# A change to a kernel

A Trainium2 kernel in raw Bass. Each change is traced through the code before it is run; then its result is given, and at the end why.

## The inputs

From the reference program:

~~~python
kernel_name = 'mk_recurrent_d2_jaxref_r8_7d2e1e'
~~~

The reference program's inputs, by name, type and shape:

~~~text
L0_attn_Z: float32 [8, 512, 128]
L0_attn_in_proj_w: float32 [512, 128]
L0_attn_conv_w: float32 [256, 4]
L0_attn_conv_b: float32 [256]
L0_attn_x_proj_w: float32 [40, 256]
L0_attn_dt_proj_w: float32 [256, 8]
L0_attn_dt_proj_b: float32 [256]
L0_attn_A_log: float32 [256, 16]
L0_attn_D: float32 [256]
L0_attn_out_proj_w: float32 [128, 256]
L0_attn_mlp_w1: float32 [512, 128]
L0_attn_mlp_b1: float32 [512]
L0_attn_mlp_w2: float32 [128, 512]
L0_attn_mlp_b2: float32 [128]
L0_attn_norm1_w: float32 [128]
L0_ffn_Wg: float32 [128, 24]
L0_ffn_W1: float32 [24, 128, 512]
L0_ffn_b1: float32 [24, 512]
L0_ffn_W2: float32 [24, 512, 128]
L0_ffn_b2: float32 [24, 128]
L0_ffn_ln_hid_w: float32 [4, 512]
L0_ffn_ln_hid_b: float32 [4, 512]
L0_ffn_ln_out_w: float32 [128]
L0_ffn_ln_out_b: float32 [128]
L1_attn_gamma: float32 [128]
L1_attn_w_qkv: float32 [3072, 128]
L1_attn_w_out: float32 [128, 1024]
L1_ffn_wg: float32 [128, 128]
L1_ffn_we: float32 [128, 128, 128]
~~~

## The kernel

This version passes the check below. Parts that the changes do not touch are left out, as marked.

~~~python
from contextlib import ExitStack
import numpy as np
import concourse.bass as bass
from concourse import mybir
F32 = mybir.dt.float32
BF16 = mybir.dt.bfloat16
U32 = mybir.dt.uint32
ALU = mybir.AluOpType
ACT = mybir.ActivationFunctionType
AX_X = mybir.AxisListType.X
P = 128
B, L, D = 8, 512, 128
# ... lines 13 to 15 left out
DI, DS, DTR, KC = 256, 16, 8, 4
# ... lines 17 to 25 left out
        self.eng, self.sem, self.n = eng, sem, 0
# ... lines 27 to 38 left out
    def sem(self, name):
        return self.ctx.enter_context(self.nc.semaphore(f"{self.tag}_{name}"))
# ... lines 41 to 55 left out
def layernorm_stage(nc, src_dram, xn_dram, x_rows, xn_rows, xnT, ident, tag, loads):
    G = 4
    steps = NT // G
    with ExitStack() as ctx:
# ... lines 60 to 91 left out
        def _(dve):
# ... lines 93 to 95 left out
            for g in range(steps + 1):
                if g < steps:
# ... lines 98 to 106 left out
                    v.tensor_scalar(rstd[:, t], mv[:, t, 1], 1e-5, None, ALU.add).then_inc(var_ready, 1)
# ... lines 108 to 125 left out
        def _(act):
            for g in range(steps + 2):
# ... lines 128 to 131 left out
                if 1 <= g <= steps:
                    act.wait_ge(scale_ready, g)
                    for n in range((g - 1) * G, g * G):
                        ins = nc.scalar.activation(xn_rows[:, n, :], x_rows[:, n, :], ACT.Identity,
                                                   scale=rstd[:, n:n + 1], bias=nm[:, n:n + 1])
                    ins.then_inc(normed, 1)
                if g >= 2:
                    act.wait_ge(turned, g - 1)
                    nc.scalar.activation(xnT[:, g - 2, KC - 1:PAD], pt[:, (g - 2) % 4, :],
                                         ACT.Copy).then_inc(evacuated, 1)
def mamba_input_stage(nc, w, xnT, xT, z, beside):
    with ExitStack() as ctx:
# ... lines 144 to 147 left out
        folded = s.sem("folded")
        product = s.sem("product")
        activated = s.sem("activated")
        block = ctx.enter_context(nc.Block())
        @block.vector
        def _(dve):
            for k in range(KC):
                nc.vector.tensor_tensor(taps[:, k, :], w["in_T"][:, 0:DI], w["conv_rows"][:, k, :],
                                        ALU.mult).then_inc(folded, 1)
            for _ in beside.vector(dve):
                pass
        def tensor_steps(pe):
            yield
            pe.wait_ge(folded, KC)
            for n in range(B * 4):
                b, e = divmod(n, 4)
                if n >= 3:
                    pe.wait_ge(activated, n - 2)
                if e < HALF:
                    for k in range(KC):
                        last = nc.tensor.matmul(pj[:, n % 3, :], taps[:, k, e * P:(e + 1) * P],
                                                xnT[:, b, k:k + L], start=(k == 0), stop=(k == KC - 1))
                else:
                    for k in range(2):
                        at = KC - 1 + (2 * (e - HALF) + k) * P
                        last = nc.tensor.matmul(pj[:, n % 3, k * DI:(k + 1) * DI], xnT[:, b, at:at + P],
                                                w["in_T"][:, DI:2 * DI], start=True, stop=True)
                last.then_inc(product, 1)
                yield
        def scalar_steps(act):
            yield
            for n in range(B * 4):
                b, e = divmod(n, 4)
                act.wait_ge(product, n + 1)
                if e < HALF:
                    nc.scalar.activation(xT[:, e, b * L:(b + 1) * L], pj[:, n % 3, :], ACT.Silu,
                                         bias=w["conv_b"][:, e:e + 1]).then_inc(activated, 1)
                else:
                    t = b * TB + 2 * (e - HALF)
                    nc.scalar.activation(z[:, t:t + 2, :].rearrange("p a b -> p (a b)"), pj[:, n % 3, :],
                                         ACT.Silu).then_inc(activated, 1)
                yield
        @block.tensor
        def _(pe):
            side_by_side(tensor_steps(pe), beside.tensor(pe))
        @block.scalar
        def _(act):
            side_by_side(scalar_steps(act), beside.scalar(act))
def side_by_side(main, beside):
    for _ in main:
        next(beside, None)
    for _ in beside:
        pass
PE_SLOTS, ACT_SLOTS, DVE_SLOTS = 4, 2, 2
def scan_stage(nc, w, xT, z, spare, beside):
    PAIRS = DS // 2
    STEPS = B * PAIRS
    RS = 4
    with ExitStack() as ctx:
        s = Scope(nc, ctx, "sc")
        negA = spare.sb("negA", [P, 2, DS])
        bc3 = s.sb("bc3", [96, 2, L], BF16)
        diagD = spare.sb("diagD", [P, HALF, P])
        dtr = s.sb("dtr", [DTR, L])
        dt = s.sb("dt", [P, 2, 2, L])
        u = s.sb("u", [P, 2, 2, L])
        lost = spare.sb("lost", [P, L])
        logs = s.sb("logs", [P, 2, L])
        rest = logs[0:96, 0, :]
        mid = logs[0:96, 1, :].bitcast(BF16)[:, 0:L]
        dA = s.sb("dA", [P, 4, 2, L])
        st = s.sb("st", [P, RS, 2, L])
        p_b = s.ps("p_b", [P, L])
        p_c = s.ps("p_c", [P, 2, L])
        p_y = s.ps("p_y", [P, TB, DI])
        p_x = s.ps("p_x", [P, L])
        chain = s.sem("chain")
        a_chain = s.sem("a_chain")
        exp_A = s.sem("exp_A")
        neg_A = s.sem("neg_A")
# ... lines 228 to 233 stand in the diff
        mag_read = s.sem("mag_read")
        ln_ready = s.sem("ln_ready")
        dt_done = s.sem("dt_done")
        u_ready = s.sem("u_ready")
        b_ready = s.sem("b_ready")
        b_used = s.sem("b_used")
        c_ready = s.sem("c_ready")
        hc_ready = s.sem("hc_ready")
        hc_used = s.sem("hc_used")
        decay_ready = s.sem("decay_ready")
        scanned = s.sem("scanned")
        diag_D = s.sem("diag_D")
        gated = s.sem("gated")
        y_turned = s.sem("y_turned")
        yT_ready = s.sem("yT_ready")
        block = ctx.enter_context(nc.Block())
        def scalar_steps(act):
            link = Chain(act, a_chain)
            def copy_dt_rank(b):
                act.wait_ge(xp_ready, b + 1)
# ... lines 254 to 259 stand in the diff
                act.wait_ge(bc_done, b + 1)
                if n:
                    act.wait_ge(u_ready, n)
                nc.scalar.activation(dt[:, b % 2, h, :], p_x[:, :], ACT.Relu, bias=w["dt_b"][:, h:h + 1])
# ... lines 264 to 269 stand in the diff
                nc.scalar.activation(xT[:, h, b * L:(b + 1) * L], p_x[:, :], ACT.Copy).then_inc(yT_ready, 1)
# ... lines 271 to 276 stand in the diff
            act.wait_ge(neg_A, 1)
            def decays(i, h):
                b, q = divmod(i, PAIRS)
                m = 2 * i + h
                if q == 0:
                    act.wait_ge(dt_done, 2 * b + h + 1)
                if m >= 4:
                    act.wait_ge(scanned, m - 3)
                for j in range(2):
                    ins = nc.scalar.activation(dA[:, m % 4, j, 1:L], dt[:, b % 2, h, 1:L], ACT.Exp,
                                               scale=negA[:, h, 2 * q + j:2 * q + j + 1])
                ins.then_inc(decay_ready, 1)
            decays(0, 0)
            decays(0, 1)
            copy_dt_rank(1)
            for i in range(STEPS):
# ... lines 293 to 298 stand in the diff
                yield
# ... lines 300 to 306 stand in the diff
                if b and q in (5, 6):
                    take_yT(b - 1, q - 5)
                if b + 2 < B and q == 7:
                    copy_dt_rank(b + 2)
            for h in range(HALF):
                take_yT(B - 1, h)
        def tensor_steps(pe):
            def x_project(b):
                if b:
                    pe.wait_ge(mag_read, 2 * b)
                if b >= 3:
                    pe.wait_ge(yT_ready, 2 * (b - 2))
                for h in range(HALF):
                    ins = nc.tensor.matmul(p_x[0:96 + DTR, :], w["xproj_T"][:, h, :], xT[:, h, b * L:(b + 1) * L],
                                           start=(h == 0), stop=(h == 1))
                ins.then_inc(xp_ready, 1)
            def dt_project(b, h):
                n = 2 * b + h
                pe.wait_ge(dr_copied, b + 1)
                if h == 0:
                    pe.wait_ge(bc_read, b + 1)
                else:
                    pe.wait_ge(mag_read, n)
                nc.tensor.matmul(p_x[:, :], w["dt_T"][:, h * P:(h + 1) * P], dtr[:, :],
                                 start=True, stop=True).then_inc(dt_product, 1)
            def broadcast_b(i, j):
                b, q = divmod(i, PAIRS)
                if q == 0 and j == 0:
                    pe.wait_ge(bc_done, b + 1)
                if i or j:
                    pe.wait_ge(b_used, 2 * i + j)
                n = 2 * q + j
                nc.tensor.matmul(p_b[:, :], w["sel"][:, n * P:(n + 1) * P], bc3[:, b % 2, :], start=True,
                                 stop=True).then_inc(b_ready, 1)
            def broadcast_c(i):
                b, q = divmod(i, PAIRS)
                if i:
                    pe.wait_ge(hc_ready, 2 * i)
                for j in range(2):
                    n = DS + 2 * q + j
                    ins = nc.tensor.matmul(p_c[:, j, :], w["sel"][:, n * P:(n + 1) * P], bc3[:, b % 2, :],
                                           start=True, stop=True)
                ins.then_inc(c_ready, 1)
            def start_y(b):
                if b:
                    pe.wait_ge(gated, b)
                else:
                    pe.wait_ge(diag_D, 1)
                for t in range(TB):
                    for h in range(HALF):
                        nc.tensor.matmul(p_y[:, t, h * P:(h + 1) * P], xT[:, h, b * L + t * P:b * L + (t + 1) * P],
                                         diagD[:, h, :], start=(t % 2 == 0 and h == 0), stop=False)
            def sum_states(i, h):
                b, q = divmod(i, PAIRS)
                if q == 0 and h == 0:
                    start_y(b)
                pe.wait_ge(hc_ready, 2 * i + h + 1)
                for j in range(2):
                    for t in range(TB):
                        ins = nc.tensor.matmul(p_y[:, t, h * P:(h + 1) * P],
                                               st[:, (2 * i + h) % RS, j, t * P:(t + 1) * P], w["ident"],
                                               is_transpose=True, start=False,
                                               stop=(q == PAIRS - 1 and h == 1 and j == 1 and t % 2 == 1))
                ins.then_inc(hc_used, 1)
            def turn_y(b, h):
                pe.wait_ge(gated, b + 1)
                if h:
                    pe.wait_ge(yT_ready, 2 * b + 1)
                else:
                    pe.wait_ge(mag_read, 2 * min(b + 3, B))
                    if b:
                        pe.wait_ge(yT_ready, 2 * b)
                for t in range(TB):
                    ins = nc.tensor.transpose(p_x[:, t * P:(t + 1) * P], z[:, b * TB + t, h * P:(h + 1) * P],
                                              w["ident"])
                ins.then_inc(y_turned, 1)
            x_project(0)
            dt_project(0, 0)
            dt_project(0, 1)
            x_project(1)
            broadcast_b(0, 0)
            for i in range(STEPS):
                b, q = divmod(i, PAIRS)
                broadcast_b(i, 1)
                if b + 1 < B:
                    if q == 1:
                        dt_project(b + 1, 0)
                    if q == 3:
                        dt_project(b + 1, 1)
                if b and q in (5, 6):
                    turn_y(b - 1, q - 5)
                if b + 2 < B and q == 7:
                    x_project(b + 2)
                yield
                if i + 1 < STEPS:
                    broadcast_b(i + 1, 0)
                if i:
                    sum_states(i - 1, 0)
                broadcast_c(i)
                yield
                if i:
                    sum_states(i - 1, 1)
                yield
                yield
                if i % 2:
                    yield
            sum_states(STEPS - 1, 0)
            sum_states(STEPS - 1, 1)
            for h in range(HALF):
                turn_y(B - 1, h)
        def vector_steps(dve):
            link = Chain(dve, chain)
            dve.wait_ge(exp_A, 1)
            nc.vector.tensor_scalar(negA[:, :, :], negA[:, :, :], -1.0, None, ALU.mult).then_inc(neg_A, 1)
            nc.vector.memset(dA[:, :, :, 0:1], 0.0).then_inc(cleared, 1)
# ... lines 422 to 445 stand in the diff
                                        ALU.mult).then_inc(u_ready, 1)
            def gate(b):
                dve.wait_ge(hc_used, 2 * PAIRS * (b + 1))
                t = slice(b * TB, (b + 1) * TB)
                nc.vector.tensor_tensor(z[:, t, :], p_y[:, :, :], z[:, t, :], ALU.mult).then_inc(gated, 1)
            def times_b(i, j):
                b, q = divmod(i, PAIRS)
                dve.wait_ge(b_ready, 2 * i + j + 1)
                if q == 0 and j == 0:
                    dve.wait_ge(u_ready, 2 * b + 2)
                m = 2 * i
                if m >= RS and j == 0:
                    dve.wait_ge(hc_used, m - RS + 2)
                nc.vector.tensor_tensor(st[:, m % RS:m % RS + 2, j, :], u[:, b % 2, :, :],
                                        p_b[:, :].unsqueeze(1).broadcast_to([P, HALF, L]),
                                        ALU.mult).then_inc(b_used, 1)
            def times_c(i, h):
                m = 2 * i + h
                dve.wait_ge(c_ready, i + 1)
# ... lines 465 to 471 stand in the diff
                b, q = divmod(i, PAIRS)
                times_b(i, 0)
                if i:
                    times_c(i - 1, 0)
                if q == 1 and b:
                    gate(b - 1)
                times_b(i, 1)
                if i:
                    times_c(i - 1, 1)
                yield
                dve.wait_ge(b_used, 2 * i + 2)
                for h in range(HALF):
                    m = 2 * i + h
                    dve.wait_ge(decay_ready, m + 1)
                    nc.vector.tensor_tensor_scan(st[:, m % RS, :, :].rearrange("p a b -> p (a b)"),
                                                 dA[:, m % 4, :, :].rearrange("p a b -> p (a b)"),
                                                 st[:, m % RS, :, :].rearrange("p a b -> p (a b)"),
# ... lines 489 to 495 stand in the diff
                if i % 4 == 3:
                    yield
            times_c(STEPS - 1, 0)
            times_c(STEPS - 1, 1)
            gate(B - 1)
        @block.scalar
        def _(act):
            side_by_side(scalar_steps(act), beside.scalar(act))
        @block.tensor
        def _(pe):
            side_by_side(tensor_steps(pe), beside.tensor(pe))
        @block.gpsimd
        def _(pool):
            for _ in beside.pool(pool):
                pass
        @block.vector
        def _(dve):
            side_by_side(vector_steps(dve), beside.vector(dve))
        @block.sync
        def _(sp):
            beside.sync(sp)
def mamba_output_stage(nc, w, yT, xn_rows, s_rows, beside):
    with ExitStack() as ctx:
        s = Scope(nc, ctx, "mo")
        z = s.sb("z", [P, NT, D])
        zT = s.sb("zT", [P, 2, L])
        hT = s.sb("hT", [P, 2, FC, L])
        sq = s.sb("sq", [P, TB, D])
        acc = s.sb("acc", [P, NT])
        eps = s.sb("eps", [P, 1])
        root = s.sb("root", [P, NT])
        p_o = s.ps("p_o", [P, L])
        p_t = s.ps("p_t", [P, 2, L])
        p_h = s.ps("p_h", [P, 3, L])
        p_m = s.ps("p_m", [P, L])
        chain = s.sem("chain")
        projected = s.sem("projected")
        o_used = s.sem("o_used")
        a_chain = s.sem("a_chain")
        eps_set = s.sem("eps_set")
        root_ready = s.sem("root_ready")
        z_ready = s.sem("z_ready")
        z_turned = s.sem("z_turned")
        zT_ready = s.sem("zT_ready")
        h_product = s.sem("h_product")
        h_ready = s.sem("h_ready")
        m_product = s.sem("m_product")
        m_used = s.sem("m_used")
        s_ready = s.sem("s_ready")
        beside.s_ready = s_ready
        block = ctx.enter_context(nc.Block())
        def tensor_steps(pe):
            pe.wait_ge(beside.weights_in, 16 * len(beside.weights))
            for b in range(B):
                if b:
                    pe.wait_ge(o_used, b)
                for j in range(TB):
                    for h in range(HALF):
                        ins = nc.tensor.matmul(p_o[:, j * D:(j + 1) * D], yT[:, h, b * L + j * P:b * L + (j + 1) * P],
                                               w["out_T"][:, h, :], start=(h == 0), stop=(h == 1))
                ins.then_inc(projected, 1)
                yield
            yield
            def hidden(b):
                pe.wait_ge(z_ready, b + 1)
                if b >= 2:
                    pe.wait_ge(zT_ready, b - 1)
                for j in range(TB):
                    ins = nc.tensor.transpose(p_t[:, b % 2, j * P:(j + 1) * P], z[:, b * TB + j, :], w["ident"])
                ins.then_inc(z_turned, 1)
                pe.wait_ge(zT_ready, b + 1)
                for f in range(FC):
                    n = FC * b + f
                    if n >= 3:
                        pe.wait_ge(h_ready, n - 2)
                    nc.tensor.matmul(p_h[:, n % 3, :], w["w1_T"][:, f * P:(f + 1) * P], zT[:, b % 2, :],
                                     start=True, stop=True).then_inc(h_product, 1)
            hidden(0)
            for b in range(B):
                if b + 1 < B:
# ... lines 576 to 585 left out
        def scalar_steps(act):
# ... lines 587 to 593 left out
            def roots(t):
                nc.scalar.activation(root[:, t], acc[:, t], ACT.Sqrt, scale=1.0 / D,
                                     bias=eps[:, 0:1]).then_inc(root_ready, 1)
# ... lines 597 to 602 left out
            for b in range(B):
# ... lines 604 to 606 left out
                nc.scalar.activation(zT[:, b % 2, :], p_t[:, b % 2, :], ACT.Copy).then_inc(zT_ready, 1)
                for f in range(FC):
# ... lines 609 to 612 left out
                    nc.scalar.activation(hT[:, b % 2, f, :], p_h[:, n % 3, :], ACT.Gelu,
                                         bias=w["b1"][:, f:f + 1]).then_inc(h_ready, 1)
# ... lines 615 to 622 left out
        def vector_steps(dve):
# ... lines 624 to 639 left out
            for b in range(B + 1):
                if b < B:
# ... lines 642 to 644 left out
                    nc.vector.tensor_tensor(z[:, t, :], rows(p_o), xn_rows[:, t, :], ALU.add).then_inc(o_used, 1)
# ... lines 646 to 651 left out
            for b in range(B):
                t = slice(b * TB, (b + 1) * TB)
                link(nc.vector.tensor_tensor(s_rows[:, t, :], z[:, t, :],
                                             w["b2"][:, :].unsqueeze(1).broadcast_to([P, TB, D]), ALU.add))
                dve.wait_ge(m_product, b + 1)
                nc.vector.tensor_tensor(s_rows[:, t, :], rows(p_m), s_rows[:, t, :], ALU.add).then_inc(m_used, 1)
# ... lines 658 to 689 left out
def routing_programs(nc, ctx, w, r, xnT, wg, cfg, tag, scratch):
# ... lines 691 to 715 left out
    S = scratch.sb("S", [P, NT])
# ... lines 717 to 788 left out
    def scalar(act):
        yield from [None] * gaps[3]
        act.wait_ge(shifted, 1)
        for t in range(NT):
            nc.scalar.activation(ex[:, t, :], lg[:, t, :], ACT.Exp, bias=nmx[:, t:t + 1],
# ... lines 794 to 796 left out
        if r.GT is not None:
            for b in range(B):
                act.wait_ge(g_turned, b + 1)
                nc.scalar.activation(gate_rows(r.GT, b * TB, TB), p_l[0:E, b % 2, :], ACT.Copy).then_inc(g_copied, 1)
    def vector(dve):
        link = Chain(dve, chain)
# ... lines 803 to 814 left out
        v.tensor_tensor(d21[:, :], mx[:, :, 1], mx[:, :, 0], ALU.subtract)
# ... lines 816 to 822 left out
        for i in range(steps):
            for k in range(2):
                ins = v.tensor_tensor(acc[k][:, i + 1, :], acc[k][:, i, :],
                                      m[k][:, i * groups:(i + 1) * groups, :].rearrange("p a b -> p (a b)"), ALU.add)
# ... lines 827 to 837 left out
        for k in range(2):
# ... lines 839 to 845 left out
            link(v.tensor_reduce(loc[:, k, :], ex[:, :, :], AX_X, ALU.add))
        link(v.tensor_scalar(valid[:, :, :], loc[:, :, :], float(C), None, ALU.is_lt))
        if split:
            link(v.scalar_tensor_tensor(out=lo[:, :, :], in0=lo_e[:, :, :], scalar=float(C), in1=loc[:, :, :],
                                        op0=ALU.mult, op1=ALU.add))
            link(v.tensor_tensor(lo[:, :, :], lo[:, :, :], valid[:, :, :], ALU.mult))
            link(v.tensor_scalar(rows[:, :, :], valid[:, :, :], -1000.0, 1000.0, ALU.mult, ALU.add))
            link(v.tensor_tensor(lo[:, :, :], lo[:, :, :], rows[:, :, :], ALU.add))
# ... lines 854 to 863 left out
        link(v.scalar_tensor_tensor(out=rows[:, :, :], in0=idx[:, :, :], scalar=float(row), in1=loc[:, :, :],
                                    op0=ALU.mult, op1=ALU.add))
        link(v.tensor_tensor(rows[:, :, :], rows[:, :, :], valid[:, :, :], ALU.mult))
        if groups > 1:
            for k in range(2):
                ins = v.tensor_tensor(rows[:, k, :].rearrange("p (a b) -> p a b", b=groups),
                                      rows[:, k, :].rearrange("p (a b) -> p a b", b=groups),
                                      w["group_base"][:, 0:groups].unsqueeze(1).broadcast_to([P, steps, groups]),
                                      ALU.add)
# ... lines 873 to 876 left out
        link(v.tensor_tensor(den[:, :], g[:, 0, :], g[:, 1, :], ALU.add))
# ... lines 878 to 886 left out
        link(v.tensor_tensor(tabf[:, :, :], tabf[:, :, :], pt[:, :, 1, :], ALU.add))
        link(v.tensor_copy(r.tab[:, :, :], tabf[:, :, :]))
        if r.GT is not None:
            link(v.tensor_tensor(ex[:, :, :], m[0][:, :, :], bcast(r.wk[:, 0, :], E), ALU.mult))
            link(v.tensor_tensor(lg[:, :, :], m[1][:, :, :], bcast(r.wk[:, 1, :], E), ALU.mult))
            v.tensor_tensor(ex[:, :, :], ex[:, :, :], lg[:, :, :], ALU.add).then_inc(g_ready, 1)
        yield
    return Programs(tensor, scalar, vector)
class Moe0Experts:
# ... lines 896 to 984 left out
    def pool(self, pool):
# ... lines 986 to 1005 left out
        def weigh(u):
# ... lines 1007 to 1012 left out
            nc.gpsimd.tensor_tensor(ro, ro, self.w["ln_b"][:, g, :], ALU.add).then_inc(self.weighted, 1)
# ... lines 1014 to 1116 left out
    def scalar(self, act):
        nc, bank, ro = self.nc, self.bank, self.ro
        def copy_turned(e):
            act.wait_ge(self.piece_made, 5 * e + 1)
            nc.scalar.activation(self.xgT[:, e % 2, :], bank[:, 5 * e % 2, 0:HG * CP], ACT.Copy).then_inc(
                self.piece_read, 1)
        copy_turned(0)
        for e in range(E0):
            if e >= 2:
                act.wait_ge(self.stored1[e % 2], 16 * (e // 2))
            for h in range(HG):
                k = 5 * e + 1 + h
                act.wait_ge(self.piece_made, k + 1)
                nc.scalar.activation(self.out1[:, e % 2, h, :], bank[0:CP, k % 2, :], ACT.Copy).then_inc(
# ... lines 1131 to 1136 left out
        def diagonals(t):
            if t < NT:
                if t >= 2:
                    act.wait_ge(self.biased, t - 1)
                for k in range(2):
                    ins = nc.scalar.activation(self.diag[:, t % 2, k, :], self.w["ident"], ACT.Copy,
# ... lines 1143 to 1148 left out
        for u in range(self.UNITS + 4):
# ... lines 1150 to 1154 left out
            if 2 <= u < self.UNITS + 2:
# ... lines 1156 to 1159 left out
                for t in range(2 * n, 2 * n + 2):
                    nc.scalar.activation(ro[:, t % 6, :], self.hb[:, t % 4, :], ACT.Identity,
                                         scale=self.rstd[:, t:t + 1], bias=self.nm[:, t:t + 1]).then_inc(
                                             self.centred, 1)
            yield
            if 1 <= u <= self.UNITS:
                act.wait_ge(self.var_ready, 2 * u)
                t = slice(2 * u - 2, 2 * u)
                nc.scalar.activation(self.rstd[:, t], self.mv[:, t, 1], ACT.Ln, bias=self.eps[:, 0:1]).then_inc(
# ... lines 1169 to 1171 left out
            if u < self.UNITS:
                for t in range(2 * u, 2 * u + 2):
# ... lines 1174 to 1177 left out
                    nc.scalar.activation(self.hb[:, t % 4, :], bank[:, t % 2, :], ACT.Copy).then_inc(
# ... lines 1179 to 1182 left out
        def copy_out(e):
# ... lines 1184 to 1186 left out
            nc.scalar.activation(self.out2[:, e % 2, :, :].rearrange("p a b -> p (a b)"), bank[0:CP, 1, :],
                                 ACT.Copy).then_inc(self.out2_ready, 1)
        for e in range(E0):
            for h in range(HG):
# ... lines 1191 to 1194 left out
                nc.scalar.activation(self.rT[:, n % 3, :], bank[:, 0, 0:FC * CP], ACT.Copy).then_inc(self.rT_ready, 1)
# ... lines 1196 to 1200 left out
    def vector(self, dve):
        nc, r, v = self.nc, self.r, self.nc.vector
        link = Chain(dve, self.chain)
        v.memset(self.eps[:, :], 1e-6).then_inc(self.eps_set, 1)
        yield from [None] * (DVE_SLOTS * (E0 + 1))
        for u in range(self.UNITS + 4):
# ... lines 1207 to 1212 left out
            if 1 <= u <= self.UNITS:
# ... lines 1214 to 1217 left out
                link(v.scalar_tensor_tensor(out=half, in0=self.mv[:, t, 1], scalar=1e-6, in1=half,
                                            op0=ALU.add, op1=ALU.mult))
                link(v.scalar_tensor_tensor(out=y, in0=half, scalar=1.5, in1=y, op0=ALU.add, op1=ALU.mult))
# ... lines 1221 to 1223 left out
class Moe0Output:
# ... lines 1225 to 1282 left out
    def weigh_on_pool(self, pool, q):
# ... lines 1284 to 1289 left out
        nc.gpsimd.tensor_tensor(o, o, w["ln_out_b"][:, :].unsqueeze(1).broadcast_to([P, 4, D]),
                                ALU.add).then_inc(self.weighted, 1)
# ... lines 1292 to 1302 left out
    def scalar(self, act):
# ... lines 1304 to 1308 left out
        def centre(t):
            nc.scalar.activation(self.o[:, t, :], self.o[:, t, :], ACT.Identity, scale=self.rstd[:, t:t + 1],
                                 bias=self.nm[:, t:t + 1]).then_inc(self.centred, 1)
# ... lines 1312 to 1327 left out
    def vector(self, dve):
        r, v, w = self.r, self.nc.vector, self.w
        link = Chain(dve, self.chain)
# ... lines 1331 to 1336 left out
        for u in range(2 * B):
            for t in range(2 * u, 2 * u + 2):
# ... lines 1339 to 1341 left out
                link(v.scalar_tensor_tensor(out=self.o[:, t, :], in0=self.yk[:, t % 4, 0, :],
                                            scalar=r.wk[:, 0, t:t + 1], in1=self.bank[:, j * D:(j + 1) * D],
                                            op0=ALU.mult, op1=ALU.add))
                v.scalar_tensor_tensor(out=self.o[:, t, :], in0=self.yk[:, t % 4, 1, :], scalar=r.wk[:, 1, t:t + 1],
                                       in1=self.o[:, t, :], op0=ALU.mult, op1=ALU.add).then_inc(self.combined, 1)
            pair = slice(2 * u, 2 * u + 2)
            dve.wait_ge(self.combined, 2 * u + 2)
            link(v.tensor_tensor(self.o[:, pair, :], self.o[:, pair, :], self.xn_rows[:, pair, :], ALU.add))
# ... lines 1350 to 1355 left out
            ins = v.tensor_scalar(self.nm[:, pair], self.mv[:, pair, 1], 1e-6, None, ALU.add)
# ... lines 1357 to 1365 left out
        for c in (2, 3):
# ... lines 1367 to 1370 left out
            v.tensor_tensor(o, o, w["ln_out_b"][:, :].unsqueeze(1).broadcast_to([P, 8, D]),
                            ALU.add).then_inc(self.weighted, 1)
        dve.wait_ge(self.x_in, 16)
        for c in range(4):
# ... lines 1375 to 1378 left out
            link(v.tensor_tensor(self.x_rows[:, t, :], self.x_rows[:, t, :], self.o[:, t, :], ALU.add))
# ... lines 1380 to 1384 left out
def attention_input_stage(nc, w, xn_dram, x_rows, xn_rows, xaT, M, N, loads):
    with ExitStack() as ctx:
# ... lines 1387 to 1438 left out
        def _(dve):
            link = Chain(dve, chain)
            v = nc.vector
            for g in range(B + 2):
                if g < B:
# ... lines 1444 to 1449 left out
                    v.tensor_scalar(rstd[:, tiles(g)], mv[:, tiles(g), 1], 1e-5, None, ALU.add).then_inc(var_ready, 1)
# ... lines 1451 to 1514 left out
        def _(act):
            act.wait_ge(consts_in, 16 * len(loads))
            for g in range(B + 5):
# ... lines 1518 to 1520 left out
                if 1 <= g <= B:
                    act.wait_ge(scale_ready, g)
                    for t in range((g - 1) * TB, g * TB):
                        ins = nc.scalar.activation(xn_rows[:, t, :], x_rows[:, t, :], ACT.Identity,
                                                   scale=rstd[:, t:t + 1], bias=nm[:, t:t + 1])
# ... lines 1526 to 1529 left out
                if 2 <= g <= B + 1:
# ... lines 1531 to 1534 left out
                    nc.scalar.activation(xnT[:, b % 2, :], p_n[:, b % 2, :], ACT.Copy).then_inc(evacuated, 1)
                if 3 <= g <= B + 2:
                    b = g - 3
                    act.wait_ge(a_turned, b + 1)
                    nc.scalar.activation(xaT[:, b, :], p_a[:, b % 2, :], ACT.Copy, scale=w["gamma"]).then_inc(
                        xaT_ready, 1)
                if 3 <= g <= 6:
# ... lines 1542 to 1544 left out
                    nc.scalar.activation(dst, p_w[:, n % 2, :], ACT.Copy,
                                         scale=SCALE if n < 2 else 1.0).then_inc(fold_copied, 1)
                if g >= 5:
# ... lines 1548 to 1551 left out
                    nc.scalar.activation(xn_rows[:, tiles(b), :].rearrange("p a d -> p (a d)"), p_l[:, b % 2, :],
                                         ACT.Copy).then_inc(lg_copied, 1)
def attention_stage(nc, w, xaT, M, N, s_rows, beside):
    NI = B * NH
    BANKS = [(3,), (2, 0), (1,)]
    with ExitStack() as ctx:
# ... lines 1558 to 1659 left out
        def scalar_steps(act):
            def copy_query(n):
# ... lines 1662 to 1664 left out
                nc.scalar.activation(qT[:, n % 3, :], p_q[:, :], ACT.Copy).then_inc(q_copied, 1)
            def copy_value(k):
# ... lines 1667 to 1671 left out
                nc.scalar.activation(V[:, b % 2, t, half * 512:(half + 1) * 512], value_bank(k),
                                     ACT.Copy).then_inc(v_copied, 1)
            def exps(n):
# ... lines 1675 to 1678 left out
                for k, tiles in enumerate(BANKS):
                    act.wait_ge(maxed, 3 * n + k + 1)
                    for i in tiles:
                        bank, c = SIM_AT[i]
                        K = (i + 1) * P
                        ins = nc.scalar.activation(pr[:, n % 2, bank, c:c + K], p_s[:, bank, c:c + K], ACT.Exp,
                                                   bias=nmx[:, n % 2, i:i + 1], accum_out=sums[:, n % 3, i:i + 1])
# ... lines 1686 to 1698 left out
        def vector_steps(dve):
# ... lines 1700 to 1709 left out
            def add_head(n):
# ... lines 1711 to 1713 left out
                for i in range(TB):
# ... lines 1715 to 1717 left out
                    else:
                        ins = v.scalar_tensor_tensor(out=o, in0=p_o[:, i, :], scalar=sums[:, n % 3, i:i + 1], in1=o,
                                                     op0=ALU.mult, op1=ALU.add)
# ... lines 1721 to 1752 left out
class Moe1:
# ... lines 1754 to 1783 left out
        self.S, self.d21, self.nmx, self.den = (s.sb(n, [P, NT]) for n in ("S", "d21", "nmx", "den"))
# ... lines 1785 to 1838 left out
    def pool(self, pool):
        nc, r, w = self.nc, self.r, self.w
        link = Chain(pool, self.p_chain)
        iota = w["iota"]
        for c in range(self.NC):
# ... lines 1844 to 1849 left out
            for i in range(c * TB, (c + 1) * TB):
                for k in range(2):
                    if i == 0:
                        ins = nc.gpsimd.tensor_copy(self.acc[k][:, 0, :], self.m[k][:, 0, :])
                    else:
                        ins = nc.gpsimd.tensor_tensor(self.acc[k][:, i, :], self.acc[k][:, i - 1, :],
                                                      self.m[k][:, i, :], ALU.add)
# ... lines 1857 to 1957 left out
    def scalar(self, act):
        nc = self.nc
        yield from [None] * self.EXP_STEP
        for t in range(NT):
            if t % TB == 0:
                act.wait_ge(self.shifted, t // TB + 1)
            nc.scalar.activation(self.lg[:, t, :], self.lg[:, t, :], ACT.Exp, bias=self.nmx[:, t:t + 1],
# ... lines 1965 to 1970 left out
        def copy_turned(q):
# ... lines 1972 to 1974 left out
            nc.scalar.activation(self.xgT[:, q % 2, :], self.bank[:, 0:2 * P], ACT.Copy).then_inc(self.xT_ready, 1)
        copy_turned(0)
        for q in range(self.NP):
# ... lines 1978 to 1980 left out
            nc.scalar.activation(self.out[:, q % 4, :, :].rearrange("p i d -> p (i d)"), self.bank[:, 2 * D:4 * D],
                                 ACT.Copy).then_inc(self.copied, 1)
# ... lines 1983 to 1991 left out
    def vector(self, dve):
        r, v = self.r, self.nc.vector
        link = Chain(dve, self.chain)
# ... lines 1995 to 2006 left out
        def split_index():
# ... lines 2008 to 2012 left out
            v.tensor_tensor(self.d21[:, :], mx[:, :, 1], mx[:, :, 0], ALU.subtract).then_inc(self.split, 1)
        def place(n):
# ... lines 2015 to 2020 left out
            link(v.tensor_reduce(self.loc[:, k, t], self.ex[:, :, :], AX_X, ALU.add))
# ... lines 2022 to 2034 left out
        def locate():
            valid, lo, loc = self.valid, self.lo, self.loc
            link(v.tensor_scalar(valid[:, :, :], loc[:, :, :], float(C1), None, ALU.is_lt))
            link(v.scalar_tensor_tensor(out=lo[:, :, :], in0=self.lo_e[:, :, :], scalar=float(C1), in1=loc[:, :, :],
                                        op0=ALU.mult, op1=ALU.add))
            link(v.tensor_tensor(lo[:, :, :], lo[:, :, :], valid[:, :, :], ALU.mult))
            link(v.tensor_scalar(rows[:, :, :], valid[:, :, :], -1000.0, 1000.0, ALU.mult, ALU.add))
            v.tensor_tensor(lo[:, :, :], lo[:, :, :], rows[:, :, :], ALU.add).then_inc(self.lo_ready, 1)
            dve.wait_ge(self.lo_ready, 1)
            link(v.scalar_tensor_tensor(out=rows[:, :, :], in0=self.idx[:, :, :], scalar=float(C1), in1=loc[:, :, :],
                                        op0=ALU.mult, op1=ALU.add))
            link(v.tensor_tensor(rows[:, :, :], rows[:, :, :], valid[:, :, :], ALU.mult))
            link(v.tensor_copy(r.back[:, :, :], rows[:, :, :]))
        def gates():
# ... lines 2049 to 2051 left out
            link(v.tensor_tensor(den[:, :], g[:, 0, :], g[:, 1, :], ALU.add))
# ... lines 2053 to 2058 left out
        def table():
            dve.wait_ge(self.tabled, self.NC)
            link(v.tensor_scalar(self.tabf[:, :], self.bank[:, 0:self.HI], float(NT), None, ALU.mult))
            link(v.tensor_tensor(self.tabf[:, :], self.tabf[:, :], self.bank[:, self.HI:2 * self.HI], ALU.add))
            v.tensor_copy(r.tab[:, 0, :], self.tabf[:, :]).then_inc(self.tab_ready, 1)
        def combine(u):
            for t in range(2 * u, 2 * u + 2):
# ... lines 2066 to 2068 left out
                v.scalar_tensor_tensor(out=o, in0=self.yk[:, t % 4, 1, :], scalar=r.wk[:, 1, t:t + 1], in1=o,
                                       op0=ALU.mult, op1=ALU.add).then_inc(self.combined, 1)
# ... lines 2071 to 2090 left out
        for b in range(B):
# ... lines 2092 to 2095 left out
            v.tensor_tensor(self.x_rows[:, t, :], self.x_rows[:, t, :], self.o[:, t, :], ALU.add).then_inc(
# ... lines 2097 to 2253 left out
~~~

## The check

Each version is built for the chip and then run in the instruction-level simulator with its race detector on. The run must end, and the outputs must be finite and agree with the reference within bounds. A version can fail by a data race, a semaphore race, a deadlock, NaN or inf, wrong values, a read of memory that it has not written, or a refusal by the build. The simulator fills memory that was never written with NaN and refuses most reads of bytes that still belong to an earlier tile.

## Change 1, to the kernel above

~~~diff
--- before.py
+++ after.py
@@ -228,6 +228,9 @@
         cleared = s.sem("cleared")
         xp_ready = s.sem("xp_ready")
         dr_copied = s.sem("dr_copied")
+        hi_copied = s.sem("hi_copied")
+        mid_copied = s.sem("mid_copied")
+        sum_ready = s.sem("sum_ready")
         bc_read = s.sem("bc_read")
         bc_done = s.sem("bc_done")
         dt_product = s.sem("dt_product")
@@ -254,6 +257,11 @@
                 if b:
                     act.wait_ge(dt_product, 2 * b)
                 nc.scalar.activation(dtr[:, :], p_x[96:96 + DTR, :], ACT.Copy).then_inc(dr_copied, 1)
+                nc.scalar.activation(bc3[:, b % 2, :], p_x[0:96, :], ACT.Copy).then_inc(hi_copied, 1)
+            def copy_mid(b):
+                act.wait_ge(bc_read, b + 1)
+                nc.scalar.activation(mid, rest, ACT.Copy)
+                nc.scalar.activation(bc3[32:64, b % 2, :], rest[32:64, :], ACT.Copy).then_inc(mid_copied, 1)
             def softplus_logs(b, h):
                 n = 2 * b + h
                 act.wait_ge(dt_product, n + 1)
@@ -264,6 +272,7 @@
                 nc.scalar.activation(lost[:, :], p_x[:, :], ACT.Abs, bias=w["dt_b"][:, h:h + 1]).then_inc(mag_read, 1)
                 act.wait_ge(mag_read, n + 1)
                 link(nc.scalar.activation(logs[:, 0, :], lost[:, :], ACT.Exp, scale=-1.0))
+                nc.scalar.activation(lost[:, :], logs[:, 0, :], ACT.Identity, bias=1.0).then_inc(sum_ready, 1)
                 nc.scalar.activation(logs[:, 1, :], logs[:, 0, :], ACT.Ln, bias=1.0).then_inc(ln_ready, 1)
             def take_yT(b, h):
                 act.wait_ge(y_turned, 2 * b + h + 1)
@@ -271,6 +280,7 @@
             nc.scalar.preload_act_table_set("natural_log_exp_and_others")
             nc.scalar.activation(negA[:, :, :], w["A_log"][:, :, :], ACT.Exp).then_inc(exp_A, 1)
             copy_dt_rank(0)
+            copy_mid(0)
             softplus_logs(0, 0)
             softplus_logs(0, 1)
             act.wait_ge(cleared, 1)
@@ -293,6 +303,8 @@
                 b, q = divmod(i, PAIRS)
                 if i + 1 < STEPS:
                     decays(i + 1, 0)
+                if b + 1 < B and q == 1:
+                    copy_mid(b + 1)
                 yield
                 if i + 1 < STEPS:
                     decays(i + 1, 1)
@@ -300,7 +312,7 @@
                 if i % 4 == 3:
                     yield
                 if b + 1 < B:
-                    if q == 1:
+                    if q == 2:
                         softplus_logs(b + 1, 0)
                     if q == 4:
                         softplus_logs(b + 1, 1)
@@ -422,24 +434,22 @@
             for h in range(HALF):
                 ins = nc.vector.tensor_scalar(diagD[:, h, :], w["ident"], w["D"][:, h:h + 1], None, ALU.mult)
             ins.then_inc(diag_D, 1)
-            def split_bc(b):
-                dve.wait_ge(dr_copied, b + 1)
-                hi = bc3[:, b % 2, :]
-                link(nc.vector.tensor_copy(hi, p_x[0:96, :]))
-                nc.vector.tensor_tensor(rest, p_x[0:96, :], hi, ALU.subtract).then_inc(bc_read, 1)
-                dve.wait_ge(bc_read, b + 1)
-                link(nc.vector.tensor_copy(mid, rest))
-                nc.vector.tensor_copy(bc3[32:64, b % 2, :], mid[32:64, :])
+            def split_rest(b):
+                dve.wait_ge(hi_copied, b + 1)
+                nc.vector.tensor_tensor(rest, p_x[0:96, :], bc3[:, b % 2, :], ALU.subtract).then_inc(bc_read, 1)
+            def split_low(b):
+                dve.wait_ge(mid_copied, b + 1)
                 nc.vector.tensor_tensor(bc3[64:96, b % 2, :], rest[64:96, :], mid[64:96, :],
                                         ALU.subtract).then_inc(bc_done, 1)
                 dve.wait_ge(bc_done, b + 1)
             def softplus(b, h):
                 n = 2 * b + h
                 em = logs[:, 0, :]
+                dve.wait_ge(sum_ready, n + 1)
+                link(nc.vector.scalar_tensor_tensor(out=lost[:, :], in0=lost[:, :], scalar=-1.0, in1=em,
+                                                    op0=ALU.add, op1=ALU.subtract))
                 dve.wait_ge(ln_ready, n + 1)
-                link(nc.vector.tensor_scalar(lost[:, :], em, 1.0, 1.0, ALU.add, ALU.subtract))
-                link(nc.vector.tensor_tensor(lost[:, :], em, lost[:, :], ALU.subtract))
-                link(nc.vector.tensor_tensor(lost[:, :], lost[:, :], logs[:, 1, :], ALU.add))
+                link(nc.vector.tensor_tensor(lost[:, :], logs[:, 1, :], lost[:, :], ALU.subtract))
                 nc.vector.tensor_tensor(dt[:, b % 2, h, :], dt[:, b % 2, h, :], lost[:, :], ALU.add).then_inc(dt_done, 1)
                 dve.wait_ge(dt_done, n + 1)
                 nc.vector.tensor_tensor(u[:, b % 2, h, :], dt[:, b % 2, h, :], xT[:, h, b * L:(b + 1) * L],
@@ -465,7 +475,8 @@
                 dve.wait_ge(scanned, m + 1)
                 nc.vector.tensor_tensor(st[:, m % RS, :, :], st[:, m % RS, :, :], p_c[:, :, :],
                                         ALU.mult).then_inc(hc_ready, 1)
-            split_bc(0)
+            split_rest(0)
+            split_low(0)
             for h in range(HALF):
                 softplus(0, h)
             for i in range(STEPS):
@@ -489,7 +500,9 @@
                                                  0.0, ALU.mult, ALU.add).then_inc(scanned, 1)
                 if b + 1 < B:
                     if q == 0:
-                        split_bc(b + 1)
+                        split_rest(b + 1)
+                    if q == 1:
+                        split_low(b + 1)
                     if q in (3, 6):
                         softplus(b + 1, (q - 3) // 3)
                 yield
~~~

### Trace

**Step 1. The diff in order.**
- Hunk 1: new semaphores `hi_copied`, `mid_copied`, `sum_ready`.
- Hunk 2: in `copy_dt_rank(b)` ScalarE also writes `bc3[:, b % 2, :]` from `p_x[0:96, :]`. New `copy_mid(b)` writes `mid` (in `logs[:,1]`) and `bc3[32:64, b % 2, :]`.
- Hunk 3: in `softplus_logs`, an Identity with bias 1.0 writes `lost` and increments `sum_ready`.
- Hunk 4: `copy_mid(0)` in the ScalarE prologue.
- Hunk 5: `copy_mid(b + 1)` at q == 1.
- Hunk 6: `softplus_logs(b + 1, 0)` moves from q == 1 to q == 2.
- Hunk 7: VectorE's `split_bc` becomes `split_rest` and `split_low`; `softplus` computes the lost part differently.
- Hunks 8 and 9: `split_rest(0)`, `split_low(0)` in the prologue; then at q == 0 and q == 1.

**Step 2. Semaphores.** `hi_copied` rises once per batch and is awaited at b+1. `mid_copied` does the same. `sum_ready` rises once per (b,h) and is awaited at n+1 with n = 2b+h, so 1 to 16 over the stage. Each has ScalarE as its only incrementer. The counts match.

**Step 3. Operands.** ScalarE reads PSUM and SBUF and may write bf16 to SBUF. The slices start at 0, 32 or 64. `scalar_tensor_tensor` on `lost` and `em` has two SBUF inputs, both at partition 0. `split_low` has both inputs at 64. `split_rest` has one PSUM input. No buffer is added, so space is unchanged.

**Step 4. Is `p_x` read by two engines at once?** ScalarE issues the `dtr` copy, then the hi copy. `split_rest` begins with `dve.wait_ge(hi_copied, b + 1)`. The Trainium skill's PSUM page describes ScalarE's queue as strict FIFO, so both ScalarE reads precede the VectorE read. `dt_project(b, 0)` overwrites the bank only after `pe.wait_ge(bc_read, b + 1)`, which is behind `hi_copied`. This place is ordered.

**Step 5. `rest` and `mid`.** `split_rest(b+1)` writes `logs[:,0]`. The last ScalarE reader there was the Ln of (b,1), and `softplus(b,1)` on VectorE awaited `ln_ready` 2b+2 earlier. `copy_mid` awaits `bc_read`, then reads `rest` and writes `mid`; the last VectorE read of `logs[:,1]` was a linked instruction before `split_rest`. `split_low` awaits `mid_copied`, attached to the second ScalarE copy. `softplus_logs` overwrites both halves only after `act.wait_ge(bc_done, b + 1)`. For h = 1, `act.wait_ge(u_ready, n)` holds it behind the previous softplus.

**Step 6. `lost` and the arithmetic.** Abs writes `lost`, `mag_read` is awaited, the linked Exp reads it, then Identity writes fl(em+1). VectorE awaits `sum_ready`, then computes (sum − 1) − em. After `ln_ready` it computes Ln − that, which equals the old em − (sum − 1) + Ln up to rounding. Ln reads only `logs[:,0]`, which VectorE leaves alone. `bc3[32:64]` receives bf16 of `rest`, the same value as `mid[32:64]`. No value fault here.

**Step 7. Deadlock?** Take b = 0. VectorE issues `split_rest(1)` after the scans of i = 0; it needs `hi_copied` 2, issued by `copy_dt_rank(1)` before the ScalarE loop. At i = 1 ScalarE awaits scanned 1 for m = 4, then `bc_read` 2. VectorE at i = 1 awaits `mid_copied` 2 after its scans, whose decays were issued at ScalarE i = 0. At i = 2 ScalarE awaits `dt_product` 3, from PE at i = 1, and `bc_done` 2, from VectorE at i = 1. VectorE's softplus at i = 3 needs ScalarE i = 2. No cycle appears.

**Step 8. Are the readers of the `bc3` slot finished when ScalarE overwrites it?** The hi write formerly stood in `split_bc(b+1)` on VectorE at q == 0 of batch b, after `times_c(i - 1, ...)` had awaited `c_ready` i = 8b. That wait covered the last broadcast of batch b−1, the last reader of slot (b+1)%2. The write now goes with `copy_dt_rank`, whose calls are 0 and 1 in the prologue, then `copy_dt_rank(b + 2)` at q == 7 of batch b.

Calls 0 and 1 fill slots 0 and 1, which nothing has used. The first loop call is at i = 7, b = 0: `copy_dt_rank(2)` writes `bc3[:, 0, :]`, all 96 rows. Batch 0 reads that slot through i = 7.

**Step 9. PE order at i = 7.** `broadcast_b(7, 1)` comes first, then `x_project(2)` with `then_inc(xp_ready, 1)`, giving `xp_ready` = 3. After the yield come `broadcast_b(8, 0)`, reading slot 1, then `sum_states(6, 0)`, then `broadcast_c(7)`, which reads `bc3[:, 0, :]`. Thus `xp_ready` = 3 is given before `broadcast_c(7)` is even issued.

**Step 10. Does another ScalarE wait cover `broadcast_c(7)`?** Its completion is shown by `c_ready` = 8, or by VectorE's `times_c(7, ·)` giving `hc_ready` 15.
- `decays(8, 0)`: m = 16, awaits scanned 13.
- `decays(8, 1)`: m = 17, awaits scanned 14, the second scan of i = 6.
- `copy_dt_rank(2)`: `xp_ready` 3 and `dt_product` 4. The latter was PE's q == 3 product for batch 1.
- `x_project(2)` itself awaits `mag_read` 4 only.

None of these waits of the main program follows `broadcast_c(7)`. That matmul must moreover await `hc_ready` 14, from `times_c(6, 1)` in VectorE's trip i = 7, whereas scanned 14 comes before it. So these waits alone do not hold the ScalarE write behind the read. None of these waits orders the pair in either direction: the main ScalarE program has no wait on `c_ready`, and `broadcast_c(7)` reads the old contents with no wait on `hi_copied`.

**Step 11. Other trips.** At b = 1, i = 15: `copy_dt_rank(3)` writes slot 1, while `broadcast_c(15)` reads slot 1 after `x_project(3)`. Its `yT_ready` 2 wait concerns batch 0. The pattern of the main programs repeats through b = 5, i = 47. `broadcast_b(i, 1)` at q == 7 is safe, standing before `x_project` on PE, whose matmuls complete in program order. `copy_mid` and `split_low` write at q == 1 of the next batch, behind `split_rest`, after `times_c` awaited `c_ready`; they are ordered.

**Step 12. Weighing.** Semaphore counts, operands, `p_x`, `logs`, `lost` and progress hold. The early hi copy takes the write out from behind `c_ready` and leaves no wait in the main programs that orders it behind `broadcast_c(8b+7)` on the same slot. The overwritten C rows could also yield wrong values, but the unordered SBUF access is met first. The forecast is a data race on `bc3` between ScalarE and TensorE.

Verdict before the run: it fails with a data race (chance of passing: 4 in 100).

### Result

The version failed with a data race.

~~~text
RaceCondition: Single-core race (core 0)
WRITE(sc_bc3) without proper synchronization with prior op READ(sc_bc3) which is PE instruction #1429, but this WRITE is only synchronized with PE instructions through #1418.
Prior Instruction I-4269 :  PE Matmult out=[dt.float32@sc_p_c_set+512:[[1024, 128], [1, 512]]] in=[dt.bfloat16@sc_bc3_set:[[1024, 96], [1, 512]], dt.bfloat16@mamba_sel_set+3968:[[4096, 96], [1, 128]]] start_tensor_calc=True stop_tensor_calc=True tile_size=(128, 128) tile_position=(0, 0)  update:S[sc_c_ready]++1
Current Instruction I-2018 : ACT Activation out=[dt.bfloat16@sc_bc3_set:[[1024, 96], [1, 512]]] in=[dt.float32@sc_p_x_set:[[512, 96], [1, 512]], 0, 1, 0] func=ActivationFunctionType.Copy  update:S[sc_hi_copied]++1
~~~

## Trying a fix

Steps 8 to 11 found this. ACT I-2018 is the hi copy in `copy_dt_rank(b + 2)`; PE I-4269, instruction #1429, is the C broadcast, while the copy's waits reach only PE #1418. The repair must make that copy await the slot's last `c_ready`, count `PAIRS * (b - 1)`.

~~~diff
--- before.py
+++ after.py
@@ -258,4 +258,6 @@
                     act.wait_ge(dt_product, 2 * b)
                 nc.scalar.activation(dtr[:, :], p_x[96:96 + DTR, :], ACT.Copy).then_inc(dr_copied, 1)
+                if b >= 2:
+                    act.wait_ge(c_ready, PAIRS * (b - 1))
                 nc.scalar.activation(bc3[:, b % 2, :], p_x[0:96, :], ACT.Copy).then_inc(hi_copied, 1)
             def copy_mid(b):
~~~

For batch 2 the wait asks for `c_ready` 8, given by `broadcast_c(7)`; later batches follow by eights, up to 48. All reads of the old slot then precede the overwrite. The new risk is a deadlock, but `broadcast_c(7)` needs only `b_used` 16 and `hc_ready` 14, whose scans use decays already issued, and `x_project(2)` needs earlier `mag_read` counts. ScalarE has passed its side yields of that trip. The remaining risk lies in left-out side programs. Chance of passing: 91 in 100.

The patched version passed the check.

The run confirms that the patched version passes; it was not run on a chip. The patch cures the fault and keeps the early copy. In exchange, ScalarE's later work now also stands behind this wait. The forecast's "needs only `b_used` 16 and `hc_ready` 14" is too narrow: `broadcast_b(8, 0)`, ahead of it on TensorE, also awaits `bc_done` 2. Its remark on side programs guesses at left-out lines.

## Why change 1 failed

The deciding rule comes from the Trainium skill's architecture page, "Trainium Architecture — The Big Picture", and the code: engines run independently and only semaphores order them. In the passing kernel VectorE wrote the slot in `split_bc(2)` at i = 8, after `times_c(7, ...)` had met `dve.wait_ge(c_ready, i + 1)`, which is 8. A chip can also overwrite rows before the C broadcast named in the message reads them (not run).

The trace in hindsight. The forecast was right, by the real cause. Steps 8 to 10 decided it, and the `sum_ready` range 1 to 16 recounts correctly. The wrong values mentioned in step 12 would be a consequence of the same race; the message does not report any. Steps 5 and 6 lean on `Chain`, whose body is left out, and step 10 does not list the waits of `beside.scalar`, whose lines are only partly printed.

To carry over. When a write into a reused buffer moves to another engine or an earlier point, list the waits that stood before it at the old place. Check that at the new place the write is still ordered after every read of the old contents, by its own wait or through a chain of others, and not only after its source data.
